# A change to a kernel

A Trainium2 kernel in raw Bass. Each change is traced through the code before it is run; then its result is given, and at the end why.

## The inputs

From the reference program:

~~~python
kernel_name = 'mk_dlrm_tower_d1_rec_r8_456d15'
~~~

The reference program's inputs, by name, type and shape:

~~~text
dense_ctx: float32 [2048, 16]
ids: int32 [2048, 39]
tbl_0: float32 [1000, 16]
tbl_1: float32 [1000, 16]
tbl_2: float32 [12500, 16]
tbl_3: float32 [1000, 16]
tbl_4: float32 [12500, 16]
tbl_5: float32 [1250, 16]
tbl_6: float32 [1000, 16]
tbl_7: float32 [12500, 16]
tbl_8: float32 [1000, 16]
tbl_9: float32 [125000, 16]
tbl_10: float32 [125000, 16]
tbl_11: float32 [12500, 16]
tbl_12: float32 [12500, 16]
tbl_13: float32 [125000, 16]
tbl_14: float32 [125000, 16]
tbl_15: float32 [125000, 16]
tbl_16: float32 [1250, 16]
tbl_17: float32 [1000, 16]
tbl_18: float32 [12500, 16]
tbl_19: float32 [12500, 16]
tbl_20: float32 [1000, 16]
tbl_21: float32 [1250, 16]
tbl_22: float32 [125000, 16]
tbl_23: float32 [1250, 16]
tbl_24: float32 [1250, 16]
tbl_25: float32 [12500, 16]
tbl_26: float32 [1000, 16]
tbl_27: float32 [125000, 16]
tbl_28: float32 [125000, 16]
tbl_29: float32 [1000, 16]
tbl_30: float32 [125000, 16]
tbl_31: float32 [125000, 16]
tbl_32: float32 [1250, 16]
tbl_33: float32 [1250, 16]
tbl_34: float32 [1000, 16]
tbl_35: float32 [125000, 16]
tbl_36: float32 [1000, 16]
tbl_37: float32 [125000, 16]
tbl_38: float32 [1000, 16]
W_top1: float32 [208, 512]
b_top1: float32 [512]
W_top2: float32 [512, 256]
b_top2: float32 [256]
W_top3: float32 [256, 1]
L0_rec_W0: float32 [128, 1521]
L0_rec_b0: float32 [128]
L0_rec_W1: float32 [128, 2496]
L0_rec_b1: float32 [128]
~~~

## The kernel

This version passes the check below. Parts that the changes do not touch are left out, as marked.

~~~python
from collections import namedtuple
from contextlib import ExitStack
import concourse.bass as bass
import numpy as np
from concourse import mybir
F32 = mybir.dt.float32
F32R = mybir.dt.float32r
I32 = mybir.dt.int32
ALU = mybir.AluOpType
ACT = mybir.ActivationFunctionType
AX_X = mybir.AxisListType.X
P = 128
B, F, D = 2048, 39, 16
H1, OUT = 64, 128
TILES = B // P
HALVES = 2
DH = D // HALVES
COLS = P * DH
BANK = 512
NBANK = COLS // BANK
GROUPS = 3
P0 = GROUPS * F
SHIFT_BASE_STEP = [(0, 1), (3, 1), (6, 1), (0, 0), (17, 0)]
NX = len(SHIFT_BASE_STEP)
X_ORDER = (3, 0, 1, 2, 4)
LEFT = (NX, NX)
LEFT_SHIFTS = (18, 19)
LEFT_ROWS = 32
HALF = P // NBANK
assert LEFT_ROWS * len(LEFT_SHIFTS) == HALF
SPARE = F - LEFT_ROWS
# ... lines 32 to 37 stand in the diff
            + [f + SPARE for f in SPARE_FROM.values()])
XD = F * D
PIECES = -(-XD // P)
LAST_PIECE = XD - (PIECES - 1) * P
# ... lines 42 to 53 stand in the diff
STEPS0, STEPS1 = steps_of(UNITS0, SPLIT_AT0), steps_of(UNITS1, SPLIT_AT1)
def parts(unit):
    return (tuple(range(NBANK)),) if len(unit) * NBANK <= MOST else tuple((q,) for q in range(NBANK))
def granules(steps):
    return [(unit, banks, split) for first, second in steps for unit, split in ((first, True), (second, False))
            if unit is not None for banks in parts(unit)]
REDUCE_AT = 1
AHEAD = NBANK
NUNIT = 6
SPLIT_BANKS = 9
SPLIT_AT = (0, 3, 6, 0, 3, 5, 7, 3)
# ... lines 65 to 67 left out
QB = B // BANK
TILES_PER_Q = TILES // QB
EMBS, IDS = 2, 3
Count = namedtuple("Count", "units plains splits")
def size(steps):
    formed = granules(steps)
# ... lines 74 to 77 left out
def plus(*counts):
    return Count(*(sum(column) for column in zip(*counts)))
def split_granules(steps):
    return [(n + 1, unit) for n, (unit, _, split) in enumerate(granules(steps)) if split]
def shares_banks(order):
    unit = [unit for _, unit in split_granules(STEPS1)]
    held = [set(range(at, at + len(one))) for at, one in zip(SPLIT_AT, unit)]
    return max((n for n in range(order) if held[n] & held[order]), default=None)
C0, C1 = size(STEPS0), size(STEPS1)
PROLOGUE = Count(0, 0, 0)
L0_ODD = C0
L1_EVEN = plus(C0, C0)
# ... lines 90 to 95 stand in the diff
    return Count(*(i * per + at for per, at in zip(PER_TILE, turn)))
def products_of(steps, split):
    return sorted(pair for step in steps for pair in (step[0] if split else step[1]) or ())
PLAIN0 = products_of(STEPS0, False)
PLAIN1, SPLIT1 = products_of(STEPS1, False), products_of(STEPS1, True)
def interaction_kernel(nc, *, dense_t, ids, tables, w0_plain, b0, w1_plain, w1_split, b1,
                       wt1, bt1, wt2, bt2, wt3, ident, out):
    with ExitStack() as ctx:
        def sb(name, shape, dt=F32):
            return ctx.enter_context(nc.sbuf_tensor(name, shape, dt))
        def ps(name, shape):
            return ctx.enter_context(nc.psum_tensor(name, shape, F32))
        def sem(name):
            return ctx.enter_context(nc.semaphore(name))
        x_dram = nc.dram_tensor("x_rows", [TILES, XD + AGAIN * P, P], F32, kind="Internal").ap()
        y_dram = nc.dram_tensor("y_rows", [TILES, HALVES, H1, COLS], F32, kind="Internal").ap()
        ident_sb = sb("ident_sb", [P, P])
        ids_ring = sb("ids_ring", [P, IDS, F], I32)
        emb = [sb(f"emb{n}", [P, XD]) for n in range(EMBS)]
        x_stage = sb("x_stage", [P, PIECES, P])
        head_tiles = sb("x_tiles", [P, NX, COLS])
        x_tiles = head_tiles[0:P0]
        x_rows0 = head_tiles[0:ROWS0]
# ... lines 119 to 124 stand in the diff
        hidden = sb("hidden", [H1, COLS])
        direct0 = sb("direct0", [P, COLS])
        direct1 = sb("direct1", [P, HALVES, COLS])
        w0_sb = sb("w0_sb", [P, len(PLAIN0), OUT])
# ... lines 129 to 131 left out
        b0_sb = sb("b0_sb", [P, 1])
# ... lines 133 to 153 left out
                               for flat in (highs_flat, lows_flat))
        h1_high, h1_low = (flat[:, H1_AT:FEAT_AT].rearrange("p (m c) -> p m c", c=BANK)
                           for flat in (highs_flat, lows_flat))
        wt2_high, wt2_low = (part[:].rearrange("p n c -> p (n c)")[:, 0:M1 * HID2]
# ... lines 158 to 172 stand in the diff
        weights_high = sem("weights_high")
        weights_split = sem("weights_split")
        feat_zeroed = sem("feat_zeroed")
        dense_in = sem("dense_in")
        x_transposed = sem("x_transposed")
        x_staged = sem("x_staged")
        x_written = sem("x_written")
        x_loaded = [sem(f"x_loaded{j}") for j in range(NX)]
        left_loaded = sem("left_loaded")
        s_loaded = [sem(f"s_loaded{k}") for k in range(RX)]
        t_loaded = [[sem(f"t_loaded{h}_{j}") for j in range(RY)] for h in range(HALVES)]
        y_written = [sem(f"y_written{h}") for h in range(HALVES)]
        units_formed = sem("units_formed")
# ... lines 186 to 189 left out
        hidden_ready = sem("hidden_ready")
        l0_evacuated = sem("l0_evacuated")
# ... lines 192 to 217 left out
        def x_view(i, h, j):
            base, step = SHIFT_BASE_STEP[j]
            rows = x_dram[i]
            return bass.AP(rows.tensor, rows.offset + base * (D * P) + h * COLS,
                           [[D * P, F], [step * D * P, GROUPS], [1, COLS]])
        def spare_view(i, h, j):
            rows = x_dram[i]
            return bass.AP(rows.tensor, rows.offset + SPARE_FROM[j] * (D * P) + h * COLS,
                           [[D * P, SPARE], [1, COLS]])
        def left_view(i, h, side, q):
            rows = x_dram[i]
# ... lines 229 to 234 stand in the diff
                           [[0, UY], [RX * D * P, VX], [1, COLS]])
        def t_view(i, h, j):
            rows = y_dram[i, h]
            return bass.AP(rows.tensor, rows.offset + j * COLS, [[RY * COLS, UY], [0, VX], [1, COLS]])
        @block.sync
        def _(sp):
# ... lines 241 to 248 stand in the diff
                whole, again = to(0, PIECES - 1), to(XD, AGAIN)
                last = to((PIECES - 1) * P, 1, LAST_PIECE)
                sp.wait_ge(x_staged, i + 1)
# ... lines 252 to 264 stand in the diff
                for j in X_ORDER:
# ... lines 266 to 278 stand in the diff
                sp.dma_start(to, hidden[:]).then_inc(y_written[h], 16)
            def load_t(i, h):
                views = [t_view(i, h, j) for j in range(RY)]
# ... lines 282 to 313 stand in the diff
            sp.wait_ge(y_ready, 1)
            sp.dma_start(out.rearrange("(q b) o -> q (b o)", q=QB), y_sb).then_inc(y_out, 16)
            sp.wait_ge(y_out, 16)
        @block.gpsimd
        def _(pool):
# ... lines 319 to 328 stand in the diff
                    pool.wait_ge(x_transposed, i - EMBS + 1)
                if i > 0:
                    pool.wait_ge(ids_in, i * 16)
                if i + 1 < TILES:
# ... lines 333 to 335 left out
        def _(pe):
            def transpose_x(rows):
                pe.sem_inc(transpose_begun, 1)
                for t in range(PIECES):
                    lines = P if t < PIECES - 1 else LAST_PIECE
# ... lines 341 to 346 stand in the diff
                    rows = slice(q * HALF, (q + 1) * HALF)
                    mm = nc.tensor.matmul(acc[:, q * BANK:(q + 1) * BANK], weights[rows], unit_ring[rows, slot, 0, :],
                                          start=first, stop=False)
                mm.then_inc(plains_used, 1)
            def plain(acc, granule, weights, order, slot, rows, first, last):
                unit, banks, _ = granule
# ... lines 353 to 371 left out
            def layer(acc, steps, rows, weights, orders, done, turn, split_first=False, hook=None):
                whole, high, low = weights
                splits = formed = 0
                for step, (split_unit, plain_unit) in enumerate(steps):
                    end = step == len(steps) - 1
                    part = granules([(split_unit, plain_unit)])
                    of_split = [n for n, granule in enumerate(part) if granule[2]]
                    of_plain = [n for n, granule in enumerate(part) if not granule[2]]
                    begun = splits
                    def plain_part(n, last):
                        pe.wait_ge(units_formed, done.units + (formed + n + 1))
                        plain(acc, part[n], whole, orders[0], (turn.units + formed + n) % NUNIT, rows,
                              step == 0, last)
                    def split_part(n, last):
                        pe.wait_ge(lows_formed, done.splits + (begun + n + 1))
                        split(acc, part[n], high, low, orders[1], SPLIT_AT[begun + n], last)
                    if not of_split:
                        for n in of_plain:
                            plain_part(n, end)
                    elif end and split_first:
                        for n in of_split:
                            split_part(n, False)
                        for n in of_plain:
                            plain_part(n, True)
                    else:
                        for n, m in zip(of_plain, of_split):
                            plain_part(n, False)
                            split_part(m, end)
                    formed += len(part)
# ... lines 401 to 441 stand in the diff
                    layer1_odd(i)
            i = TILES - 1
            layer0_odd(i)
            layer1_even(i)
# ... lines 446 to 480 left out
            pe.wait_ge(x_staged, TILES)
            head1(0)
            pe.wait_ge(l0_evacuated, TILES * HALVES)
            pe.wait_ge(l1_evacuated, TILES * HALVES + 1)
# ... lines 485 to 491 left out
        def _(act):
            def stage_x(i):
                act.wait_ge(x_transposed, i + 1)
                whole = (PIECES - 1) * P
                nc.scalar.activation(x_stage[:, 0:PIECES - 1, :].rearrange("p t b -> p (t b)"), ps_x[:, 0:whole],
# ... lines 497 to 502 stand in the diff
                    shared = shares_banks(order)
                    free = done.splits if shared is None else done.splits + (shared + 1)
                    at = slice(SPLIT_AT[order], SPLIT_AT[order] + len(unit))
                    act.wait_ge(units_formed, done.units + formed)
                    if not isinstance(free, int) or free > 0:
                        act.wait_ge(splits_used, free)
                    nc.scalar.activation(high_ring[:, at, :],
                                         unit_ring[:, (turn.units + formed - 1) % NUNIT, 0:len(unit), :],
                                         ACT.Copy).then_inc(highs_formed, 1)
            def move_sums0(i):
# ... lines 513 to 519 stand in the diff
                    else:
                        act.wait_ge(y_written[0], (tile + 1) * 16)
# ... lines 522 to 534 stand in the diff
                if h == 0 and not (isinstance(i, int) and i == 0):
                    act.wait_ge(sums1, i)
                nc.scalar.activation(direct1[:].rearrange("p h c -> p (h c)").rearrange("p (b d) -> p d b", d=D)[:, h * DH:(h + 1) * DH, :], ps_1[:].rearrange("p (d b) -> p d b", d=DH),
                                     ACT.Relu, bias=b1_sb[:]).then_inc(l1_evacuated, 1)
# ... lines 539 to 556 stand in the diff
                highs1(i, L1_ODD, slice(0, AHEAD))
# ... lines 558 to 565 stand in the diff
            evacuate0(i, L0_ODD, i, 1)
            highs1(i, L1_EVEN, slice(AHEAD, None))
            move_sums0(i)
            evacuate1(i, L1_EVEN, 0)
            highs1(i, L1_LAST, slice(None))
            def feat_highs(q):
# ... lines 572 to 577 left out
                for kt, feat in enumerate((feat_a, feat_b)):
                    nc.scalar.activation(feat_high[:, kt, :], feat[:, q * BANK:(q + 1) * BANK],
                                         ACT.Copy).then_inc(feat_highs_formed, 1)
            def take1(q):
                for m in range(M1):
# ... lines 583 to 585 left out
                    nc.scalar.activation(h1_sb[:, m, :], head_banks[m], ACT.Relu,
                                         bias=bt1_sb[:, m:m + 1]).then_inc(h1_ready, 1)
# ... lines 588 to 590 left out
                    nc.scalar.activation(h1_high[:, m, :], h1_sb[:, m, :], ACT.Copy).then_inc(h1_highs_formed, 1)
            def take2(q):
                act.wait_ge(h1_used, M1 * (q + 1))
                for m in range(M2):
                    nc.scalar.activation(h2_sb[:, q, m, :], head_banks[M1 + m], ACT.Relu,
                                         bias=bt2_sb[:, m:m + 1]).then_inc(h2_ready, 1)
# ... lines 597 to 599 left out
            nc.scalar.activation(wt1_high, wt1_sb, ACT.Copy).then_inc(wt1_high_ready, 1)
            feat_highs(0)
            act.wait_ge(splits_used, ALL.splits)
            nc.scalar.activation(wt2_high, wt2_sb, ACT.Copy).then_inc(wt2_high_ready, 1)
            evacuate1(i, L1_LAST, 1)
            for q in range(QB):
                take1(q)
                if q + 1 < QB:
                    feat_highs(q + 1)
# ... lines 609 to 621 stand in the diff
                        one = tiles[:, indices[0], cols].unsqueeze(1)
                        return one.broadcast_to([one.shape[0], len(indices), BANK])
                    return tiles[:, indices[0]:indices[-1] + 1, cols]
                nc.vector.tensor_tensor(out[:, 0:len(unit) * len(banks), :], operand(left, [a for a, _ in unit]),
                                        operand(right, [b for _, b in unit]), ALU.mult).then_inc(units_formed, 1)
            def layer(steps, rows, left, right, done, turn, previous, arrived, between=()):
                recent = kinds(previous)
                plains = splits = formed = lows = 0
                def slot_free():
                    last = recent[-NUNIT:]
                    if len(last) < NUNIT:
                        return
                    if last[0]:
                        dve.wait_ge(lows_formed, done.splits + (splits - sum(last[1:])))
                    else:
                        dve.wait_ge(plains_used, done.plains + (plains - (NUNIT - 1 - sum(last[1:]))))
                for step, (split_unit, plain_unit) in enumerate(steps):
                    whole = []
                    for granule in granules([(split_unit, plain_unit)]):
                        unit, _, is_split = granule
                        arrived(unit)
# ... lines 643 to 649 stand in the diff
                        recent.append(is_split)
                        if is_split:
                            splits += 1
                            whole.append(slot[:, 0:len(unit), :])
                            continue
                        plains += 1
                        if whole:
                            at = slice(SPLIT_AT[lows], SPLIT_AT[lows] + len(split_unit))
                            dve.wait_ge(highs_formed, done.splits + (lows + 1))
                            nc.vector.tensor_tensor(low_ring[0:rows, at, :], whole.pop(0),
                                                    high_ring[0:rows, at, :].bitcast(F32),
                                                    ALU.subtract).then_inc(lows_formed, 1)
                            lows += 1
                    if step >= REDUCE_AT and step - REDUCE_AT < len(between):
                        for work in between[step - REDUCE_AT]:
# ... lines 665 to 678 stand in the diff
                    for k, j in unit:
                        if ("s", k) not in waited:
                            dve.wait_ge(s_loaded[k], (i * HALVES + h + 1) * 16)
                        if ("t", j) not in waited:
                            dve.wait_ge(t_loaded[h][j], (i + 1) * 16)
                        waited.update((("s", k), ("t", j)))
                layer(STEPS1, P, s_tiles, t_tiles[:, h], before(i, turn), turn, previous,
                      arrived, between)
            def sum0(i):
                dve.wait_ge(l0_evacuated, i * HALVES + 2)
# ... lines 689 to 693 left out
            def sum1(i):
                dve.wait_ge(l1_evacuated, i * HALVES + 3)
# ... lines 696 to 698 left out
            def sums_of(before_last, last):
                return (((lambda: sum1(before_last),) if before_last is not None else ()),
                        (lambda: sum0(last),))
            def join_sums0(i):
                dve.wait_ge(sums0_moved, i + 1)
                own = feat_b[H1:P, bass.ds(i * P, P)]
# ... lines 705 to 712 stand in the diff
            dve.wait_ge(weights_high, 1)
            nc.vector.tensor_tensor(w1_low[:], w1_split_in, w1_high[:].bitcast(F32), ALU.subtract)\
                .then_inc(weights_split, 1)
# ... lines 716 to 730 stand in the diff
            layer1(i, L1_LAST, 1, joins_of(i), previous=STEPS1)
            def feat_lows(q):
                for kt, feat in enumerate((feat_a, feat_b)):
                    dve.wait_ge(feat_highs_formed, 2 * q + kt + 1)
# ... lines 735 to 757 left out
    base, step = SHIFT_BASE_STEP[j]
# ... lines 759 to 773 left out
    for row, n, h, m in places:
# ... lines 775 to 835 left out
~~~

## The check

Each version is built for the chip and then run in the instruction-level simulator with its race detector on. The run must end, and the outputs must be finite and agree with the reference within bounds. A version can fail by a data race, a semaphore race, a deadlock, NaN or inf, wrong values, a read of memory that it has not written, or a refusal by the build. The simulator fills memory that was never written with NaN and refuses most reads of bytes that still belong to an earlier tile.

## Change 1, to the kernel above

~~~diff
--- before.py
+++ after.py
@@ -32,6 +32,7 @@
 SPARE_FROM = {0: LEFT_ROWS, 3: (LEFT_ROWS + LEFT_SHIFTS[0]) % F, 4: (LEFT_ROWS + LEFT_SHIFTS[1]) % F}
 SPARE_PAIRS = ((0, 3), (0, 4))
 ROWS0 = P0 + SPARE
+SPARE_RIGHT, SPARE_LEFT = 4, 3
 LANDED = {j: 16 * (1 + (j in SPARE_FROM)) for j in range(NX)}
 LEFT_LANDED = 16 * 2 * NBANK
 XROWS = max([b + s * (GROUPS - 1) + F for b, s in SHIFT_BASE_STEP] + [LEFT_ROWS + s for s in LEFT_SHIFTS]
@@ -42,12 +43,38 @@
 AGAIN = -(-(XROWS - F) * D // P)
 assert 0 < AGAIN < PIECES
 X_WRITES = 3
+BATCHES = ((0, 2), (2, 4), (4, 5))
+PER_PIECE = P // D
+BATCH_FIELDS = [(lo * PER_PIECE, min(hi * PER_PIECE, F)) for lo, hi in BATCHES]
+FIRST_WRITES = [1 + (lo < AGAIN) for lo, _ in BATCHES]
+def batch_of(row):
+    return next(n for n, (lo, hi) in enumerate(BATCH_FIELDS) if lo <= row % F < hi)
+def runs_by_batch(needed):
+    latest = [max(batch_of(row) for row in rows) for rows in needed]
+    runs = [[] for _ in BATCHES]
+    begin = 0
+    for r in range(1, len(latest) + 1):
+        if r == len(latest) or latest[r] != latest[begin]:
+            runs[latest[begin]].append((begin, r))
+            begin = r
+    return runs
+X_RUNS = [runs_by_batch([[r + base + step * g for g in range(GROUPS)] for r in range(F)])
+          for base, step in SHIFT_BASE_STEP]
+SPARE_RUNS = {j: runs_by_batch([[f + r] for r in range(SPARE)]) for j, f in SPARE_FROM.items()}
+LEFT_RUNS = [runs_by_batch([[r + shift for shift in shifts] for r in range(LEFT_ROWS)])
+             for shifts in ((0,), LEFT_SHIFTS)]
+def count_runs(runs):
+    return sum(len(run) for run in runs)
+FIRST_LANDED = [16 * (count_runs(X_RUNS[j]) + (count_runs(SPARE_RUNS[j]) if j in SPARE_FROM else 0))
+                for j in range(NX)]
+FIRST_LEFT_LANDED = 16 * NBANK * sum(count_runs(runs) for runs in LEFT_RUNS)
 RY, RX, UY, VX = 4, 5, 16, 8
 UNITS0 = [[LEFT], [(0, 3), (1, 3), (2, 3)], [(0, 4), (1, 4), (2, 4)]]
 UNITS1 = [[(0, j), (1, j), (2, j)] for j in range(RY)] + [[(3, j), (4, j)] for j in range(RY)]
 SPLIT_AT0, SPLIT_AT1 = (), (0, 2, 4, 6)
 MOST = 3
 S_FREE = ((1, 0, 2), NBANK * 4), ((4, 3), NBANK * 8)
+S_BEGIN, S_END = S_FREE
 def steps_of(units, split_at):
     return [(units[n - 1] if n - 1 in split_at else None, unit)
             for n, unit in enumerate(units) if n not in split_at]
@@ -90,6 +117,9 @@
 L0_EVEN = L1_LAST = plus(C0, C0, C1)
 L1_ODD = plus(C0, C0, C1, C0)
 PER_TILE = plus(C0, C0, C1, C1)
+L1_PAIRED = plus(C0, C0, C1)
+L0_PAIRED = plus(C0, C0, C1, C1)
+PAIRED = 2
 assert PER_TILE.units % NUNIT == 0 and C0.splits == 0 and C1.splits == len(SPLIT_AT)
 ALL = plus(*[PER_TILE] * TILES)
 def before(i, turn):
@@ -119,6 +149,8 @@
         left_tiles = sb("left_tiles", [P, 2, BANK])
         s_tiles = sb("s_tiles", [P, RX, COLS])
         t_tiles = sb("t_tiles", [P, HALVES, RY, COLS])
+        spare_head, spare_right = t_tiles[:, 1], s_tiles[:, SPARE_RIGHT]
+        spare_lefts = s_tiles[:, SPARE_LEFT, :].rearrange("p (a c) -> p a c", c=BANK)
         unit_ring = sb("unit_ring", [P, NUNIT, MOST, BANK])
         high_ring = sb("high_ring", [P, SPLIT_BANKS, BANK], F32R)
         low_ring = sb("low_ring", [P, SPLIT_BANKS, BANK], F32R)
@@ -158,15 +190,21 @@
                              .rearrange("p (a c) -> p a c", c=HID2) for part in (w1_high, w1_low))
         y_rows = direct0[:, 0:BANK]
         y_sb = direct0[0:P:P // QB, 0:BANK]
-        ps_x = ps("ps_x", [P, HALVES * COLS])
-        ps_0 = ps("ps_0", [P, COLS])
+        ps_x = ps("ps_x", [P, COLS])
+        ps_0 = [ps(f"ps_0{h}", [P, COLS]) for h in range(HALVES)]
         ps_1 = ps("ps_1", [P, COLS])
         head_banks = [acc[:, q * BANK:(q + 1) * BANK]
-                      for acc in (ps_x[:, 0:COLS], ps_x[:, COLS:], ps_0, ps_1) for q in range(2)]
+                      for acc in (ps_x, ps_0[0], ps_0[1], ps_1) for q in range(2)]
         consts_in = sem("consts_in")
         first_ids_in = sem("first_ids_in")
         ids_in = sem("ids_in")
         gathered = [sem(f"gathered{n}") for n in range(EMBS)]
+        first_gathered = [sem(f"first_gathered{n}") for n in range(len(BATCHES))]
+        first_transposed = sem("first_transposed")
+        first_staged = sem("first_staged")
+        first_written = [sem(f"first_written{n}") for n in range(len(BATCHES))]
+        first_x = [[sem(f"first_x{h}_{j}") for j in range(NX)] for h in range(HALVES)]
+        first_left = [sem(f"first_left{h}") for h in range(HALVES)]
         gather_begun = sem("gather_begun")
         transpose_begun = sem("transpose_begun")
         weights_summed = sem("weights_summed")
@@ -229,6 +267,20 @@
             shift, apart = ((0, 0), (LEFT_SHIFTS[0], LEFT_SHIFTS[1] - LEFT_SHIFTS[0]))[side]
             return bass.AP(rows.tensor, rows.offset + shift * (D * P) + h * COLS + q * BANK,
                            [[D * P, LEFT_ROWS], [apart * D * P, len(LEFT_SHIFTS)], [1, BANK]])
+        def first_x_view(h, j, run):
+            base, step = SHIFT_BASE_STEP[j]
+            rows = x_dram[0]
+            return bass.AP(rows.tensor, rows.offset + (base + run[0]) * (D * P) + h * COLS,
+                           [[D * P, run[1] - run[0]], [step * D * P, GROUPS], [1, COLS]])
+        def first_spare_view(h, j, run):
+            rows = x_dram[0]
+            return bass.AP(rows.tensor, rows.offset + (SPARE_FROM[j] + run[0]) * (D * P) + h * COLS,
+                           [[D * P, run[1] - run[0]], [1, COLS]])
+        def first_left_view(h, side, q, run):
+            rows = x_dram[0]
+            shift, apart = ((0, 0), (LEFT_SHIFTS[0], LEFT_SHIFTS[1] - LEFT_SHIFTS[0]))[side]
+            return bass.AP(rows.tensor, rows.offset + (shift + run[0]) * (D * P) + h * COLS + q * BANK,
+                           [[D * P, run[1] - run[0]], [apart * D * P, len(LEFT_SHIFTS)], [1, BANK]])
         def s_view(i, h, k):
             rows = x_dram[i]
             return bass.AP(rows.tensor, rows.offset + k * (D * P) + h * COLS,
@@ -241,8 +293,42 @@
             sp.dma_start(ids_ring[:, 0, :], ids[0]).then_inc(first_ids_in, 16)
             for dst, src in consts:
                 sp.dma_start(dst[:], src).then_inc(consts_in, 16)
-            sp.wait_ge(feat_zeroed, 2)
+            sp.wait_ge(feat_zeroed, 3)
             sp.dma_start(feat_b[0:D, :], dense_t).then_inc(dense_in, 16)
+            def write_first_x(n):
+                lo, hi = BATCHES[n]
+                lines = LAST_PIECE if hi == PIECES else P
+                def to(line, count):
+                    return x_dram[0, line:line + (count - 1) * P + lines].rearrange("(t p) b -> p t b", p=lines)
+                if n < len(BATCHES) - 1:
+                    sp.wait_ge(first_staged, n + 1)
+                else:
+                    sp.wait_ge(x_staged, 1)
+                sp.dma_start(to(lo * P, hi - lo), x_stage[0:lines, lo:hi, :]).then_inc(first_written[n], 16)
+                if lo < AGAIN:
+                    upto = min(hi, AGAIN)
+                    sp.dma_start(to(XD + lo * P, upto - lo), x_stage[:, lo:upto, :]).then_inc(first_written[n], 16)
+            def load_first_x(n, h):
+                head, right, lefts = (x_tiles, x_tiles[:, NX - 1, :], left_tiles) if h == 0 else \
+                    (spare_head, spare_right, spare_lefts)
+                sp.wait_ge(first_written[n], 16 * FIRST_WRITES[n])
+                for side in range(2):
+                    for q in range(NBANK):
+                        for run in LEFT_RUNS[side][n]:
+                            at = q * HALF + run[0] * len(LEFT_SHIFTS)
+                            to = q * HALF + run[1] * len(LEFT_SHIFTS)
+                            sp.dma_start(lefts[at:to, side, :], first_left_view(h, side, q, run))\
+                                .then_inc(first_left[h], 16)
+                for j in X_ORDER:
+                    tile = right if j == NX - 1 else head[:, j, :]
+                    for run in X_RUNS[j][n]:
+                        sp.dma_start(tile[run[0] * GROUPS:run[1] * GROUPS, :], first_x_view(h, j, run))\
+                            .then_inc(first_x[h][j], 16)
+                    if j in SPARE_FROM:
+                        whole = head_tiles[:, j, :] if h == 0 else tile
+                        for run in SPARE_RUNS[j][n]:
+                            sp.dma_start(whole[P0 + run[0]:P0 + run[1], :], first_spare_view(h, j, run))\
+                                .then_inc(first_x[h][j], 16)
             def write_x(i):
                 def to(line, count, lines=P):
                     return x_dram[i, line:line + (count - 1) * P + lines].rearrange("(t p) b -> p t b", p=lines)
@@ -252,13 +338,12 @@
                 sp.dma_start(whole, x_stage[:, 0:PIECES - 1, :]).then_inc(x_written, 16)
                 sp.dma_start(last, x_stage[0:LAST_PIECE, PIECES - 1:PIECES, :]).then_inc(x_written, 16)
                 sp.dma_start(again, x_stage[:, 0:AGAIN, :]).then_inc(x_written, 16)
-            def load_x(i, h, last_use=None):
-                written = i * (16 * X_WRITES) + 16 * X_WRITES
+            def load_x(i, h, last_use):
+                written = i * (16 * X_WRITES)
                 views = [x_view(i, h, j) for j in range(NX)]
                 spares = {j: spare_view(i, h, j) for j in SPARE_FROM}
                 lefts = [(side, q, left_view(i, h, side, q)) for q in reversed(range(NBANK)) for side in range(2)]
-                if last_use is not None:
-                    sp.wait_ge(units_formed, last_use)
+                sp.wait_ge(units_formed, last_use)
                 sp.wait_ge(x_written, written)
                 for side, q, view in lefts:
                     sp.dma_start(left_tiles[q * HALF:(q + 1) * HALF, side, :], view).then_inc(left_loaded, 16)
@@ -266,13 +351,27 @@
                     sp.dma_start(x_tiles[:, j, :], views[j]).then_inc(x_loaded[j], 16)
                     if j in SPARE_FROM:
                         sp.dma_start(head_tiles[P0:ROWS0, j, :], spares[j]).then_inc(x_loaded[j], 16)
-            def load_s(i, h, done=None, turn=None):
+            def load_paired_x(i):
+                sp.wait_ge(units_formed, before(i, L0_PAIRED).units)
+                sp.wait_ge(x_written, (i + 1) * (16 * X_WRITES))
+                for q in range(NBANK):
+                    for side in range(2):
+                        sp.dma_start(spare_lefts[q * HALF:(q + 1) * HALF, side, :], left_view(i + 1, 1, side, q))\
+                            .then_inc(first_left[1], 16)
+                for j in X_ORDER:
+                    tile = spare_right if j == NX - 1 else spare_head[:, j, :]
+                    sp.dma_start(tile[0:P0, :], x_view(i + 1, 1, j)).then_inc(first_x[1][j], 16)
+                    if j in SPARE_FROM:
+                        sp.dma_start(tile[P0:ROWS0, :], spare_view(i + 1, 1, j)).then_inc(first_x[1][j], 16)
+            def load_s(i, h, part, formed):
                 views = [s_view(i, h, k) for k in range(RX)]
-                for ks, formed in S_FREE:
-                    if turn is not None:
-                        sp.wait_ge(units_formed, before(done, turn).units + formed)
-                    for k in ks:
-                        sp.dma_start(s_tiles[:, k, :], views[k]).then_inc(s_loaded[k], 16)
+                if formed is not None:
+                    sp.wait_ge(units_formed, formed)
+                for k in part[0]:
+                    sp.dma_start(s_tiles[:, k, :], views[k]).then_inc(s_loaded[k], 16)
+            def load_s_behind(i, h, done, turn):
+                for part in S_FREE:
+                    load_s(i, h, part, before(done, turn).units + part[1])
             def write_y(i, h):
                 to = y_dram[i, h]
                 sp.wait_ge(hidden_ready, 2 * i + h + 1)
@@ -282,32 +381,49 @@
                 sp.wait_ge(y_written[h], 16 * (i + 1))
                 for j in range(RY):
                     sp.dma_start(t_tiles[:, h, j, :], views[j]).then_inc(t_loaded[h][j], 16)
-            write_x(0)
-            load_x(0, 0)
-            load_s(0, 0)
-            load_x(0, 1, C0.units)
-            write_y(0, 0)
-            load_t(0, 0)
-            write_y(0, 1)
-            load_t(0, 1)
-            def tile(i, first=False):
+            write_first_x(0)
+            load_first_x(0, 0)
+            load_first_x(0, 1)
+            write_first_x(1)
+            load_first_x(1, 0)
+            write_first_x(2)
+            load_first_x(2, 0)
+            load_first_x(1, 1)
+            load_first_x(2, 1)
+            load_s(0, 0, S_BEGIN, None)
+            def paired_tile(i):
+                spare_free = before(i, L1_EVEN).units
+                load_t(i, 0)
+                load_s(i, 0, S_END, spare_free)
+                load_t(i, 1)
+                load_s(i, 1, S_BEGIN, spare_free + S_BEGIN[1])
+                load_s(i, 1, S_END, spare_free + S_END[1])
+                write_x(i + 1)
+                load_x(i + 1, 0, spare_free)
+                load_s(i + 1, 0, S_BEGIN, before(i, L1_PAIRED).units + S_BEGIN[1])
+                load_paired_x(i)
+            def tile(i):
                 write_x(i + 1)
                 load_x(i + 1, 0, before(i, L1_EVEN).units)
-                if not first:
-                    write_y(i, 1)
-                    load_t(i, 1)
-                load_s(i, 1, i, L1_EVEN)
+                write_y(i, 1)
+                load_t(i, 1)
+                load_s_behind(i, 1, i, L1_EVEN)
                 load_x(i + 1, 1, before(i, L1_ODD).units)
                 write_y(i + 1, 0)
                 load_t(i + 1, 0)
-                load_s(i + 1, 0, i, L1_ODD)
-            tile(0, first=True)
-            with sp.Fori(1, TILES - 1) as i:
+                load_s_behind(i + 1, 0, i, L1_ODD)
+            for i in range(PAIRED):
+                paired_tile(i)
+            i = PAIRED
+            load_t(i, 0)
+            load_s(i, 0, S_END, before(i, L1_EVEN).units)
+            tile(i)
+            with sp.Fori(PAIRED + 1, TILES - 1) as i:
                 tile(i)
             i = TILES - 1
             write_y(i, 1)
             load_t(i, 1)
-            load_s(i, 1, i, L1_EVEN)
+            load_s_behind(i, 1, i, L1_EVEN)
             sp.wait_ge(units_formed, before(TILES - 1, L1_EVEN).units)
             sp.dma_start(wt1_sb, wt1).then_inc(head_weights_in, 16)
             sp.dma_start(wt2_sb, wt2).then_inc(head_weights_in, 16)
@@ -319,10 +435,11 @@
             def gather(i):
                 pool.sem_inc(gather_begun, 1)
                 for f in range(F):
+                    landed = gathered[i % EMBS] if i > 0 else first_gathered[batch_of(f)]
                     nc.gpsimd.indirect_dma_start(
                         out=emb[i % EMBS][:, f * D:(f + 1) * D], out_offset=None, in_=tables[f],
                         in_offset=bass.IndirectOffsetOnAxis(ap=ids_ring[:, i % IDS, f:f + 1], axis=0),
-                    ).then_inc(gathered[i % EMBS], 16)
+                    ).then_inc(landed, 16)
             pool.wait_ge(first_ids_in, 16)
             for i in range(TILES):
                 if i >= EMBS:
@@ -341,6 +458,15 @@
                     last = nc.tensor.transpose(ps_x[0:lines, t * P:(t + 1) * P], rows[:, t * P:t * P + lines],
                                                ident_sb[:])
                 last.then_inc(x_transposed, 1)
+            def transpose_first(n, rows):
+                lo, hi = BATCHES[n]
+                begin, end = BATCH_FIELDS[n]
+                pe.wait_ge(first_gathered[n], 16 * (end - begin))
+                for t in range(lo, hi):
+                    lines = P if t < PIECES - 1 else LAST_PIECE
+                    last = nc.tensor.transpose(ps_x[0:lines, t * P:(t + 1) * P], rows[:, t * P:t * P + lines],
+                                               ident_sb[:])
+                last.then_inc(first_transposed if n < len(BATCHES) - 1 else x_transposed, 1)
             def left_part(acc, slot, first):
                 weights = w0_sb[:, PLAIN0.index(LEFT), :]
                 for q in range(NBANK):
@@ -401,41 +527,50 @@
                     splits += len(of_split)
                     if step == 0 and hook is not None:
                         hook()
-            def layer0(i, turn):
-                layer(ps_0, STEPS0, ROWS0, (w0_sb, None, None), (PLAIN0, None), before(i, turn), turn)
+            def layer0(i, turn, h):
+                layer(ps_0[h], STEPS0, ROWS0, (w0_sb, None, None), (PLAIN0, None), before(i, turn), turn)
             def layer1(i, turn, split_first=False, hook=None):
                 layer(ps_1, STEPS1, P, (w1_sb, w1_high, w1_low), (PLAIN1, SPLIT1), before(i, turn), turn,
                       split_first, hook)
             pe.wait_ge(consts_in, CONSTS_LANDED)
-            pe.wait_ge(gathered[0], 16 * F)
-            transpose_x(emb[0])
+            for n in range(len(BATCHES)):
+                transpose_first(n, emb[0])
             pe.wait_ge(weights_summed, 1)
             pe.wait_ge(weights_split, 1)
-            layer0(0, PROLOGUE)
             def layer0_odd(i):
-                pe.wait_ge(l0_evacuated, i * HALVES + 1)
-                layer0(i, L0_ODD)
+                if not (isinstance(i, int) and i == 0):
+                    pe.wait_ge(l0_evacuated, i * HALVES)
+                layer0(i, L0_ODD, 1)
             def layer1_even(i, hook=None):
                 pe.wait_ge(l1_evacuated, i * HALVES + 1)
                 layer1(i, L1_EVEN, hook=hook)
-            def layer0_even(i):
-                pe.wait_ge(l0_evacuated, i * HALVES + 2)
-                layer0(i, L0_EVEN)
-            def layer1_odd(i, turn=L1_ODD, split_first=False):
+            def layer0_even(i, turn=L0_EVEN):
+                pe.wait_ge(l0_evacuated, i * HALVES + 1)
+                layer0(i, turn, 0)
+            def layer1_odd(i, turn=L1_ODD, split_first=False, hook=None):
                 pe.wait_ge(l1_evacuated, i * HALVES + 2)
-                layer1(i, turn, split_first)
+                layer1(i, turn, split_first, hook)
             def next_x(i, n, count):
                 pe.wait_ge(x_staged, i)
                 pe.wait_ge(gathered[n], count)
                 transpose_x(emb[n])
-            layer0_odd(0)
-            layer1_even(0, hook=lambda: next_x(1, 1, 16 * F))
-            layer0_even(0)
-            layer1_odd(0)
-            with pe.Fori(0, (TILES - EMBS) // EMBS) as turn:
+            def gathers(i):
+                return ((i + 1) // EMBS) * (16 * F) if i % EMBS else (i // EMBS) * (16 * F)
+            layer0(0, PROLOGUE, 0)
+            for i in range(PAIRED):
+                layer0_odd(i)
+                layer1_even(i)
+                layer1_odd(i, L1_PAIRED, hook=lambda: next_x(i + 1, (i + 1) % EMBS, gathers(i + 1)))
+                layer0_even(i, L0_PAIRED)
+            i = PAIRED
+            layer0_odd(i)
+            layer1_even(i, hook=lambda: next_x(i + 1, (i + 1) % EMBS, gathers(i + 1)))
+            layer0_even(i)
+            layer1_odd(i)
+            with pe.Fori(0, (TILES - 2 - PAIRED) // EMBS) as turn:
                 for n in range(EMBS):
-                    i = turn * EMBS + (n + 1)
-                    next_x(i + 1, n, (turn + 2) * (16 * F))
+                    i = turn * EMBS + (PAIRED + 1 + n)
+                    next_x(i + 1, (PAIRED + n) % EMBS, turn * (16 * F) + gathers(PAIRED + 2 + n))
                     layer0_odd(i)
                     layer1_even(i)
                     layer0_even(i)
@@ -497,6 +632,19 @@
                                      ACT.Copy)
                 nc.scalar.activation(x_stage[0:LAST_PIECE, PIECES - 1, :], ps_x[0:LAST_PIECE, whole:whole + P],
                                      ACT.Copy).then_inc(x_staged, 1)
+            def stage_first(n):
+                lo, hi = BATCHES[n]
+                if n < len(BATCHES) - 1:
+                    act.wait_ge(first_transposed, n + 1)
+                    nc.scalar.activation(x_stage[:, lo:hi, :].rearrange("p t b -> p (t b)"), ps_x[:, lo * P:hi * P],
+                                         ACT.Copy).then_inc(first_staged, 1)
+                else:
+                    act.wait_ge(x_transposed, 1)
+                    nc.scalar.activation(x_stage[0:LAST_PIECE, PIECES - 1, :],
+                                         ps_x[0:LAST_PIECE, lo * P:lo * P + P], ACT.Copy).then_inc(x_staged, 1)
+            def write_y(i, h):
+                act.wait_ge(hidden_ready, 2 * i + h + 1)
+                act.dma_start(y_dram[i, h], hidden[:]).then_inc(y_written[h], 16)
             def highs1(i, turn, which):
                 done = before(i, turn)
                 for order, (formed, unit) in list(enumerate(split_granules(STEPS1)))[which]:
@@ -513,7 +661,7 @@
                 act.wait_ge(sums0, i + 1)
                 nc.scalar.activation(feat_b[H1:P, bass.ds(i * P, P)], direct0_sums[0:H1, :],
                                      ACT.Copy).then_inc(sums0_moved, 1)
-            def evacuate0(i, turn, tile, h):
+            def evacuate0(i, turn, tile, h, write=False):
                 if not (isinstance(tile, int) and tile == 0):
                     if h == 0:
                         act.wait_ge(y_written[1], tile * 16)
@@ -522,13 +670,15 @@
                 elif h == 1:
                     act.wait_ge(y_written[0], 16)
                 act.wait_ge(plains_used, before(i, turn).plains + C0.plains)
-                nc.scalar.activation(hidden[:], ps_0[0:H1, :], ACT.Relu, bias=b0_sb[0:H1]).then_inc(hidden_ready, 1)
+                nc.scalar.activation(hidden[:], ps_0[h][0:H1, :], ACT.Relu, bias=b0_sb[0:H1]).then_inc(hidden_ready, 1)
+                if write:
+                    write_y(tile, h)
                 if h == 0 and not (isinstance(tile, int) and tile == 0):
                     act.wait_ge(sums0, tile)
-                nc.scalar.activation(direct0[h * H1:(h + 1) * H1, :].rearrange("p (b d) -> p d b", d=DH), ps_0[H1:P, :].rearrange("p (d b) -> p d b", d=DH),
+                nc.scalar.activation(direct0[h * H1:(h + 1) * H1, :].rearrange("p (b d) -> p d b", d=DH), ps_0[h][H1:P, :].rearrange("p (d b) -> p d b", d=DH),
                                      ACT.Relu, bias=b0_sb[H1:P]).then_inc(l0_evacuated, 1)
             def evacuate1(i, turn, h):
-                if turn == L1_LAST:
+                if isinstance(i, int) and i == TILES - 1 and h == 1:
                     act.wait_ge(plains_used, before(i, turn).plains + C1.plains)
                 else:
                     act.wait_ge(splits_used, before(i, turn).splits + C1.splits)
@@ -539,18 +689,34 @@
             act.sem_inc(l1_evacuated, 1)
             act.wait_ge(consts_in, CONSTS_LANDED)
             nc.scalar.activation(w1_high[:], w1_split_in, ACT.Copy).then_inc(weights_high, 1)
-            stage_x(0)
-            evacuate0(0, PROLOGUE, 0, 0)
+            for n in range(len(BATCHES)):
+                stage_first(n)
+            evacuate0(0, PROLOGUE, 0, 0, write=True)
             def next_x(i):
-                act.wait_ge(x_written, i * (16 * X_WRITES))
+                if isinstance(i, int) and i == 1:
+                    for n in range(len(BATCHES)):
+                        act.wait_ge(first_written[n], 16 * FIRST_WRITES[n])
+                else:
+                    act.wait_ge(x_written, (i - 1) * (16 * X_WRITES))
                 stage_x(i)
-            def tile(i, first=False):
-                if not first:
+            def paired_tile(i):
+                highs1(i, L1_EVEN, slice(0, AHEAD))
+                evacuate0(i, L0_ODD, i, 1, write=True)
+                highs1(i, L1_EVEN, slice(AHEAD, None))
+                move_sums0(i)
+                evacuate1(i, L1_EVEN, 0)
+                highs1(i, L1_PAIRED, slice(0, AHEAD))
+                next_x(i + 1)
+                highs1(i, L1_PAIRED, slice(AHEAD, None))
+                evacuate1(i, L1_PAIRED, 1)
+                evacuate0(i, L0_PAIRED, i + 1, 0, write=True)
+            def tile(i, staged=False):
+                if not staged:
                     next_x(i + 1)
                 highs1(i, L1_EVEN, slice(0, AHEAD))
                 evacuate0(i, L0_ODD, i, 1)
-                if first:
-                    next_x(1)
+                if staged:
+                    next_x(i + 1)
                 highs1(i, L1_EVEN, slice(AHEAD, None))
                 move_sums0(i)
                 evacuate1(i, L1_EVEN, 0)
@@ -558,8 +724,10 @@
                 evacuate0(i, L0_EVEN, i + 1, 0)
                 highs1(i, L1_ODD, slice(AHEAD, None))
                 evacuate1(i, L1_ODD, 1)
-            tile(0, first=True)
-            with act.Fori(1, TILES - 1) as i:
+            for i in range(PAIRED):
+                paired_tile(i)
+            tile(PAIRED, staged=True)
+            with act.Fori(PAIRED + 1, TILES - 1) as i:
                 tile(i)
             i = TILES - 1
             highs1(i, L1_EVEN, slice(0, AHEAD))
@@ -609,13 +777,15 @@
                 take2(q)
         @block.vector
         def _(dve):
-            def form_left(slot):
-                nc.vector.tensor_tensor(unit_ring[:, slot, 0, :], left_tiles[:, 0, :], left_tiles[:, 1, :],
+            def form_left(slot, lefts):
+                nc.vector.tensor_tensor(unit_ring[:, slot, 0, :], lefts[:, 0, :], lefts[:, 1, :],
                                         ALU.mult).then_inc(units_formed, 1)
             def form(out, granule, left, right):
                 unit, banks, _ = granule
                 cols = slice(banks[0] * BANK, (banks[-1] + 1) * BANK)
                 def operand(tiles, indices):
+                    if set(indices) == {NX - 1} and tiles is spare:
+                        return spare_right[0:ROWS0, cols].unsqueeze(1).broadcast_to([ROWS0, len(indices), BANK])
                     if len(indices) == 1:
                         return tiles[:, indices[0], cols].rearrange("p (q c) -> p q c", c=BANK)
                     if len(set(indices)) == 1:
@@ -643,7 +813,7 @@
                         slot_free()
                         slot = unit_ring[0:rows, (turn.units + formed) % NUNIT]
                         if unit == [LEFT]:
-                            form_left((turn.units + formed) % NUNIT)
+                            form_left((turn.units + formed) % NUNIT, spare_lefts if left is spare else left_tiles)
                         else:
                             form(slot, granule, left, right)
                         formed += 1
@@ -665,14 +835,24 @@
                             work()
             def layer0(i, turn, tile, h, previous=STEPS1):
                 waited = set()
+                paired = isinstance(tile, int) and (tile == 0 or (h == 1 and tile <= PAIRED))
                 def arrived(unit):
-                    if unit == [LEFT]:
-                        dve.wait_ge(left_loaded, (tile * HALVES + h + 1) * LEFT_LANDED)
-                        return
                     for j in sorted({j for pair in unit for j in pair} - waited):
-                        dve.wait_ge(x_loaded[j], (tile * HALVES + h + 1) * LANDED[j])
+                        if paired:
+                            more = tile * (LEFT_LANDED if unit == [LEFT] else LANDED[j])
+                            if unit == [LEFT]:
+                                dve.wait_ge(first_left[h], FIRST_LEFT_LANDED + more)
+                            else:
+                                dve.wait_ge(first_x[h][j], FIRST_LANDED[j] + more)
+                        else:
+                            nth = 1 if isinstance(tile, int) and tile <= 1 else tile * HALVES + (h - 2)
+                            if unit == [LEFT]:
+                                dve.wait_ge(left_loaded, nth * LEFT_LANDED)
+                            else:
+                                dve.wait_ge(x_loaded[j], nth * LANDED[j])
                         waited.add(j)
-                layer(STEPS0, ROWS0, x_rows0, x_rows0, before(i, turn), turn, previous, arrived)
+                tiles = spare if paired and h == 1 else x_rows0
+                layer(STEPS0, ROWS0, tiles, tiles, before(i, turn), turn, previous, arrived)
             def layer1(i, turn, h, between=(), previous=STEPS1 + STEPS0):
                 waited = set()
                 def arrived(unit):
@@ -705,8 +885,10 @@
                 nc.vector.tensor_tensor(own, own, direct0_sums[H1:P, :], ALU.add).then_inc(sums0_joined, 1)
             def joins_of(i):
                 return ((lambda: join_sums0(i),),)
+            spare = spare_head[0:ROWS0]
             first, last = (f(set(range(NX)) - set(SPARE_FROM)) for f in (min, max))
             nc.vector.memset(head_tiles[P0 // 32 * 32:P, first:last + 1, :], 0.0).then_inc(feat_zeroed, 1)
+            nc.vector.memset(spare_head[P0 // 32 * 32:P, first:last + 1, :], 0.0).then_inc(feat_zeroed, 1)
             nc.vector.memset(feat_b[0:H1, :], 0.0).then_inc(feat_zeroed, 1)
             dve.wait_ge(consts_in, CONSTS_LANDED)
             nc.vector.tensor_tensor(w0_sb[:], w0_plain_in[:, 0], w0_plain_in[:, 1], ALU.add).then_inc(weights_summed, 1)
@@ -716,15 +898,19 @@
             dve.wait_ge(weights_summed, 1)
             dve.wait_ge(weights_split, 1)
             layer0(0, PROLOGUE, 0, 0, previous=())
-            layer0(0, L0_ODD, 0, 1, previous=STEPS0)
-            layer1(0, L1_EVEN, 0, sums_of(None, 0), previous=STEPS0 + STEPS0)
-            layer0(0, L0_EVEN, 1, 0)
-            layer1(0, L1_ODD, 1, joins_of(0))
-            with dve.Fori(1, TILES - 1) as i:
-                layer0(i, L0_ODD, i, 1)
-                layer1(i, L1_EVEN, 0, sums_of(i - 1, i))
+            for i in range(PAIRED):
+                layer0(i, L0_ODD, i, 1, previous=STEPS0 if i == 0 else STEPS1 + STEPS0)
+                layer1(i, L1_EVEN, 0, sums_of(i - 1 if i > 0 else None, i), previous=STEPS0 + STEPS0)
+                layer1(i, L1_PAIRED, 1, joins_of(i), previous=STEPS1)
+                layer0(i, L0_PAIRED, i + 1, 0)
+            def tile(i, previous):
+                layer0(i, L0_ODD, i, 1, previous=previous)
+                layer1(i, L1_EVEN, 0, sums_of(i - 1, i), previous=previous + STEPS0)
                 layer0(i, L0_EVEN, i + 1, 0)
                 layer1(i, L1_ODD, 1, joins_of(i))
+            tile(PAIRED, STEPS1 + STEPS0)
+            with dve.Fori(PAIRED + 1, TILES - 1) as i:
+                tile(i, STEPS1)
             i = TILES - 1
             layer0(i, L0_ODD, i, 1)
             layer1(i, L1_EVEN, 0, sums_of(i - 1, i))
~~~

### Trace

1. The diff in order.
 - Constants: `BATCHES`, `BATCH_FIELDS`, run lists, `FIRST_LANDED`, `FIRST_LEFT_LANDED`, `S_BEGIN`/`S_END`, `L1_PAIRED`, `L0_PAIRED`, `PAIRED = 2`.
 - Buffers: `spare_head` aliases `t_tiles[:, 1]`, `spare_right` aliases `s_tiles[:, 4]`, `spare_lefts` aliases `s_tiles[:, 3]`. `ps_x` shrinks to 1024 columns and `ps_0` becomes two tensors.
 - Semaphores: `first_gathered`, `first_transposed`, `first_staged`, `first_written`, `first_x`, `first_left`.
 - Sync queue: batched first writes and loads, `load_paired_x`, `paired_tile`, new order of `load_t`/`load_s`/`load_x`.
 - Pool: tile 0 gathers increment `first_gathered`.
 - PE: `transpose_first`, `ps_0[h]`, paired order, moved hooks, new loop bounds.
 - ACT: `stage_first`, `write_y` on ACT, paired tiles, new condition in `evacuate1`.
 - DVE: spare operands, new waits in `layer0`, third memset, paired order.

2. Constants. XD = 624, PIECES = 5, LAST_PIECE = 112, COLS = 1024, NBANK = 2, HALF = 64, XROWS = 56, AGAIN = 3. `BATCH_FIELDS` = (0,16), (16,32), (32,39) and `FIRST_WRITES` = [2, 2, 1]. `write_first_x(0)` writes lines 0:256 and 624:880, batch 1 writes 256:512 and 880:1008, batch 2 writes 512:624. Highest row needed is 55, whose field is 16, so batch 1, and line 55*16+16 = 896 lies inside 1008. Closed.

3. Do the runs cover every partition with the right counts? Left side 0: (0,16) in batch 0 and (16,32) in batch 1. Side 1 with shifts 18, 19: (0,13) batch 1, (13,21) batch 2, (21,32) batch 0. That is 5 runs, so `FIRST_LEFT_LANDED` = 16*2*5 = 160, matching the nested loops over q and side. Spare runs: one for j=0, two for j=3, two for j=4. A run of batch n also reads earlier batches, and the sync engine has already waited for those in program order. Counts agree.

4. PSUM space: `ps_x` 2 banks, `ps_0` 2+2, `ps_1` 2, total 8. Five transposes take 640 columns of 1024. The space is exactly full and legal.

5. Is a bank shared by a write and a read in the prologue? `transpose_first(1, ...)` waits only `first_gathered[1]` and writes `ps_x` columns 256:512, bank 0. `stage_first(0)` on ACT reads columns 0:256, also bank 0, after `first_transposed` reaches 1. Nothing orders the two. The bytes are disjoint, and sixteen gathers feed batch 1, so overlap in time depends on how late ACT is. The Trainium skill (PSUM) says a TensorE write and a ScalarE read of one bank and quadrant in the same cycle collide even at disjoint columns. This remains a possible conflict, not a certain one.

6. Are the spare buffers free when overwritten? `load_t(0, 1)` waits `y_written[1] >= 16`; that write follows `hidden_ready` 2, which follows `plains_used` of both layer 0 halves, which follows DVE's reads. `load_s(0, 0, S_END, ...)` waits units_formed 10, the end of layer 0 (C0.units = 1+2+2 = 5, twice). `load_paired_x(0)` waits 10+16+16 = 42, after all layer 1 reads. Initial zeros of spare rows come from the new memset, guarded by `feat_zeroed` 3. For tile 1 those rows of j = 1, 2 hold finite t data; the weights that meet them are packed in omitted lines, so their effect stays open.

7. `y_written` has two issuers. For h=1, ACT writes tiles 0 and 1, sync writes tile 2 onward; sync issues (2,1) after `hidden_ready` 6, and `evacuate0` for (2,0) has already waited `y_written[1] >= 32`. For h=0, ACT writes tiles 0 to 2, and sync's tile 3 follows a wait for 48. Ordered.

8. Paired tile 0, progress. ACT forms highs 0 and 1 of `L1_PAIRED` before `next_x(1)`; the PE hook runs after step 0, which needs just those two splits. Sync reaches `write_x(1)` only after issuing the s and t loads for (0,1). `next_x(1)` waits for `first_written` 32, 32, 16; later ones wait (i-1)*48, matching 48 increments from each `write_x`. `evacuate1` now tests the tile number, needed since `L1_PAIRED` equals `L1_LAST`. No cycle here.

9. Gathers: `gathers(1)` = 624 on semaphore 1, `gathers(2)` = 624 on semaphore 0 (tile 0 no longer counts there), `gathers(3)` = 1248. The PE loop makes 6 trips, i = 3 to 14; first trip waits `gathers(4)` = 1248 on semaphore 0. Correct.

10. Do the waits on `left_loaded` and `x_loaded` match the issued loads? Only `load_x` increments them; `load_paired_x` uses `first_left[1]` and `first_x[1]`. Sequence of calls: `paired_tile(0)` issues (1,0) as number 1, `paired_tile(1)` issues (2,0) as number 2, `tile(2)` issues (3,0) as number 3 and (3,1) as number 4.
 DVE computes `nth = 1 if isinstance(tile, int) and tile <= 1 else tile * HALVES + (h - 2)`. Tile 1, h 0: 1, correct. Tile 2, h 0: 4-2 = 2, correct. Tile 3, h 0: `paired` is false, so nth = 6-2 = 4, while its own load is number 3.

11. Can number 4 arrive anyway? DVE in `tile(PAIRED, ...)` calls `layer0(2, L0_EVEN, 3, 0)`. Its first unit is `[LEFT]`, so it waits `left_loaded >= 4 * 64 = 256`. After `load_x(3, 0, ...)` the value is 3*64 = 192. The next increments come from `load_x(i + 1, 1, before(i, L1_ODD).units)` with i = 2, which waits units_formed 2*42 + 5+5+16+5 = 115. DVE has formed 84+26 = 110, and the missing five are the granules of the very layer held at the wait. DVE waits for sync and sync waits for DVE. Other issuers of `left_loaded`: none. The cycle is closed on every schedule.

12. Weighing: the bank sharing of step 5 depends on timing and comes earlier in the run if it bites. The cycle of step 11 is certain, at tile 2 of 16, with integer counts that no schedule changes. The forecast is a hang: DVE stays at 192 of 256 on `left_loaded`, the sync engine at 110 of 115 on `units_formed`.

Verdict before the run: it deadlocks (chance of passing: 3 in 100).

### Result

The version failed with a data race.

~~~text
PsumBankConflict: PSUM bank conflict (core 0): PE WRITE(ps_x) and the earlier Activation READ(ps_x) both use PSUM bank 0, partitions 0-31, and nothing orders them: the earlier instruction is Activation instruction #2 and engine PE is only synchronized with Activation instructions through #0.
Prior Instruction I-4451 : ACT Activation wait:S[first_transposed]>=1 out=[dt.float32@x_stage_set:[[640, 128], [1, 256]]] in=[dt.float32@ps_x_set:[[1024, 128], [1, 256]], 0, 1, 0] func=ActivationFunctionType.Copy  update:S[first_staged]++1
Current Instruction I-2540 :  PE Matmult wait:S[first_gathered1]>=256 out=[dt.float32@ps_x_set+256:[[1024, 128], [1, 128]]] in=[dt.float32@ident_sb_set:[[128, 128], [1, 128]], dt.float32@emb0_set+256:[[624, 128], [1, 128]]] start_tensor_calc=True stop_tensor_calc=True is_transpose=True tile_size=(128, 128) tile_position=(0, 0) 
~~~

## Trying a fix

Step 5 found it: PE writes `ps_x` from column 256 after `first_gathered1` >= 256, while Activation #2 reads columns 0:256 of bank 0; PE is synchronized only through #0. It needs `first_staged` before batch 1. Steps 10 and 11's wrong `nth` is mended too.

~~~diff
--- before.py
+++ after.py
@@ -463,4 +463,6 @@
                 begin, end = BATCH_FIELDS[n]
                 pe.wait_ge(first_gathered[n], 16 * (end - begin))
+                if lo * P % BANK:
+                    pe.wait_ge(first_staged, n)
                 for t in range(lo, hi):
                     lines = P if t < PIECES - 1 else LAST_PIECE
@@ -846,5 +848,5 @@
                                 dve.wait_ge(first_x[h][j], FIRST_LANDED[j] + more)
                         else:
-                            nth = 1 if isinstance(tile, int) and tile <= 1 else tile * HALVES + (h - 2)
+                            nth = tile if isinstance(tile, int) and tile <= PAIRED else tile * HALVES + (h - 1 - PAIRED)
                             if unit == [LEFT]:
                                 dve.wait_ge(left_loaded, nth * LEFT_LANDED)
~~~

Batch 1 now waits for the copy of batch 0, which needs no later PE work, so no cycle arises; batch 2 starts bank 1 and needs no wait. The new `nth` gives 1, 2, 3, 4 for (1,0), (2,0), (3,0), (3,1), and 28 for (15,1), matching the issued loads. The remaining risk is a hidden fault in the head, whose banks moved onto `ps_0[0]`, or in left-out weights; it weighs less than the two closed faults. Chance of passing: 80 in 100.

The patched version passed the check.

The pass confirms that both edits together satisfy the check; no run tested the new `nth` alone, and the patched version was not run on a chip. The patch cures the bank conflict. It gives up only the overlap of batch 1's transposes with the copy of batch 0; batch 2 keeps its overlap with the copy of batch 1. The printed code shows no other place to mend.

## Why change 1 failed

The rule is in the message and in the Trainium skill's PSUM page: a TensorE write and a ScalarE read may not overlap on one bank and quadrant, even at disjoint columns. A chip would be harmed whenever they overlap in time, with error 1004 and mostly wrong read data (not run). Before the change, the prologue transposed all of tile 0 before its one staging, and later transposes waited for `x_staged`.

For the counts, a wait must cover its own load on its semaphore and must not count a later load that is issued only after the waiting work. Before the change every load of x raised `left_loaded` and `x_loaded[j]`, so `tile * HALVES + h + 1` was that ordinal.

The trace in hindsight. Step 5 found the reported pair, quoted its banks and then closed with "This remains a possible conflict, not a certain one". That fits a chip, where harm depends on overlap in time, but the check looks for ordering. The printed code has none in either direction: PE waits on `first_gathered[n]`, ACT on `first_transposed`. Whichever came first, the other would be unordered, so the check meets the conflict on every schedule.

Step 12 then forecast the hang of step 11 as the certain outcome, although the race lies in the prologue, before any `layer0`. With both certain, the earlier one wins.

Steps 10 and 11 recount correctly, but the hang was never seen in a run: the first run stopped before it, and the patched version has the right ordinals.

To carry over. When PSUM work such as a whole-tile transpose is cut into batches, check each batch's write against the previous batch's evacuation by bank and quadrant, not by column. If no chain of waits, direct or through other engines, orders the two in either direction, count it as a certain race for the checker, ranked by where it comes in the run.
